# A change to a kernel

A Trainium2 kernel in Tile for eight cores. Each change is traced through the code before it is run; then its result is given, and at the end why.

## The inputs

From the reference program:

~~~python
kernel_name = 'mk_adaln_d1_jaxref_r8_ef8d47'
~~~

The reference program's inputs, by name, type and shape, before any split over the cores:

~~~text
L0_attn_x: bfloat16 [16, 256, 128]
L0_attn_inW_f: bfloat16 [512, 128]
L0_attn_convW_f: bfloat16 [256, 1, 4]
L0_attn_convB_f: bfloat16 [256]
L0_attn_xpW_f: bfloat16 [40, 256]
L0_attn_dtW_f: bfloat16 [256, 8]
L0_attn_dtB_f: bfloat16 [256]
L0_attn_Alog_f: bfloat16 [256, 16]
L0_attn_Dp_f: bfloat16 [256]
L0_attn_outW_f: bfloat16 [128, 256]
L0_attn_inW_b: bfloat16 [512, 128]
L0_attn_convW_b: bfloat16 [256, 1, 4]
L0_attn_convB_b: bfloat16 [256]
L0_attn_xpW_b: bfloat16 [40, 256]
L0_attn_dtW_b: bfloat16 [256, 8]
L0_attn_dtB_b: bfloat16 [256]
L0_attn_Alog_b: bfloat16 [256, 16]
L0_attn_Dp_b: bfloat16 [256]
L0_attn_outW_b: bfloat16 [128, 256]
L0_ffn_router_w: bfloat16 [8, 128]
L0_ffn_w1: bfloat16 [8, 128, 256]
L0_ffn_w2: bfloat16 [8, 256, 128]
L0_c: bfloat16 [16, 128]
L0_wmod: bfloat16 [128, 768]
~~~

## The kernel

This version passes the check below.

~~~python
from concourse import mybir
import concourse.bass as bass
AF = mybir.ActivationFunctionType
ALU = mybir.AluOpType
BF = mybir.dt.bfloat16
F32 = mybir.dt.float32
U32 = mybir.dt.uint32
def input_shard_spec():
    ax = ("core_a", "core_b", "hbm")
    return {"L0_attn_x": (ax, None, None), "L0_c": (ax, None)}
def kernel(tc, ins, outs):
    nc = tc.nc
    I = {k[3:]: v for k, v in ins.items()}
    out = outs[0]
    S = ("f", "b")
    W = lambda name, s: I[f"attn_{name}_{s}"]
    with tc.sbuf_pool(name="const", bufs=1) as cp, \
            tc.sbuf_pool(name="work", bufs=1) as wp, \
            tc.tile_pool(name="scratch", bufs=1, space=bass.MemoryType.DRAM) as dp, \
            tc.tile_pool(name="psum", bufs=2, space=bass.MemoryType.PSUM) as pp:
        def big(name):
            return pp.tile([128, 1024], F32, name=name, tag="big")
        def acc(name):
            return pp.tile([128, 512], F32, name=name, tag="acc")
        def misc(name):
            return pp.tile([128, 512], F32, name=name, tag="misc")
        def k1(shape, dt, name):
            return wp.tile(shape, dt, name=name, tag="k1", bufs=13)
        with tc.manual_schedule():
            body(nc, tc, I, S, W, out, cp, wp, dp, big, acc, misc, k1)
def body(nc, tc, I, S, W, out, cp, wp, dp, big, acc, misc, k1):
    crow = cp.tile([2, 128], BF, name="crow")
    rowsA = cp.tile([4, 128], BF, name="rowsA")
    rowsB = cp.tile([8, 128], BF, name="rowsB")
    x_sb = cp.tile([128, 4, 128], BF, name="x_sb")
    cw = cp.tile([128, 4, 4], BF, name="cw")
    wmod = cp.tile([128, 768], BF, name="wmod")
    al = cp.tile([128, 4, 16], BF, name="al")
    w1 = cp.tile([128, 8, 256], BF, name="w1")
    w2 = cp.tile([128, 16, 128], BF, name="w2")
    rw = cp.tile([8, 128], BF, name="rw")
    inw, xpn, dtn, own = {}, {}, {}, {}
    for s in S:
        inw[s] = k1([128, 4, 128], BF, f"inw_{s}")
        xpn[s] = cp.tile([40, 256], BF, name=f"xpn_{s}")
        dtn[s] = cp.tile([128, 2, 8], BF, name=f"dtn_{s}")
        own[s] = cp.tile([128, 256], BF, name=f"own_{s}")
    def ld_cw(eng, i):
        eng.dma_start(out=cw[:, 2 * i:2 * i + 2, :],
                      in_=W("convW", S[i])[:, :, :].rearrange("(c p) o k -> p c (o k)", p=128))
    def ld_row(eng, t, r, ap):
        eng.dma_start(out=t[r:r + 2, :], in_=ap.rearrange("(c p) -> c p", c=2))
    def ld_inw(s):
        nc.sync.dma_start(out=inw[s][:], in_=W("inW", s)[:, :].rearrange("(c p) d -> p c d", p=128))
    def ld_small(i):
        s = S[i]
        nc.sync.dma_start(out=xpn[s][:], in_=W("xpW", s)[:, :])
        nc.sync.dma_start(out=dtn[s][:], in_=W("dtW", s)[:, :].rearrange("(c p) r -> p c r", p=128))
        nc.sync.dma_start(out=al[:, 2 * i:2 * i + 2, :], in_=W("Alog", s)[:, :].rearrange("(c p) n -> p c n", p=128))
    nc.sync.dma_start(out=x_sb[:].rearrange("p (b j) d -> p b (j d)", b=2),
                      in_=I["attn_x"][:, :, :].rearrange("b (p j) d -> p b (j d)", j=2))
    nc.sync.dma_start(out=crow[:], in_=I["c"][:, :])
    ld_cw(nc.sync, 0)
    ld_inw("f")
    nc.sync.dma_start(out=wmod[:], in_=I["wmod"][:, :])
    ld_small(0)
    ld_inw("b")
    ld_cw(nc.sync, 1)
    ld_small(1)
    for r, (nm, s) in enumerate((("convB", "b"), ("dtB", "b"), ("Dp", "f"), ("Dp", "b"))):
        ld_row(nc.sync, rowsB, 2 * r, W(nm, s)[:])
    for s in S:
        nc.sync.dma_start(out=own[s][:], in_=W("outW", s)[:, :])
    nc.sync.dma_start(out=rw[:], in_=I["ffn_router_w"][:, :])
    ones = cp.tile([128, 128], F32, name="ones")
    nc.vector.memset(ones[:], 1.0)
    ident = cp.tile([128, 128], BF, name="ident")
    identf = cp.tile([128, 128], F32, name="identf")
    for t in (ident, identf):
        nc.gpsimd.affine_select(t[:], ones[:], pattern=[[1, 128]], compare_op=ALU.is_equal,
                                fill=0.0, base=0, channel_multiplier=-1)
    ld_row(nc.gpsimd, rowsA, 0, W("convB", "f")[:])
    ld_row(nc.gpsimd, rowsA, 2, W("dtB", "f")[:])
    warm = cp.tile([128, 512], BF, name="warm")
    nc.vector.memset(warm[:], 0.0)
    zs = cp.tile([128, 2, 1026], BF, name="zs")
    nc.vector.memset(zs[:], 0.0)
    hpad = cp.tile([128, 2, 262], BF, name="hpad")
    nc.vector.memset(hpad[:, :, 0:3], 0.0)
    nc.vector.memset(hpad[:, :, 259:262], 0.0)
    nhalf = cp.tile([128, 4], F32, name="nhalf")
    nc.vector.memset(nhalf[:], -0.5)
    ebase = cp.tile([128, 8], F32, name="ebase")
    nc.vector.memset(ebase[:], 2.718281828459045)
    xpT, dtT = {}, {}
    for s in S:
        xpT[s] = cp.tile([128, 2, 48], BF, name=f"xpT_{s}")
        dtT[s] = cp.tile([8, 256], BF, name=f"dtT_{s}")
        nc.vector.memset(xpT[s][:, :, 24:32], 0.0)
    pw = big("ps_warm")
    psm = pw[:, 512:536]
    def warmup(n, w=512):
        for _ in range(n):
            nc.tensor.matmul(pw[:, 0:w], lhsT=warm[:, 0:128], rhs=warm[:, 0:w], start=True, stop=True)
    warmup(5)
    diagc = {0: None, 1: None}
    for i in range(2):
        diagc[i] = wp.tile([128, 2, 4, 128], BF, name=f"diagc{i}", tag="k2", bufs=2)
    def mk_diagc(i, cs):
        for c in cs:
            nc.gpsimd.affine_select(diagc[i][:, c, :, :], cw[:, 2 * i + c, :].unsqueeze(2).to_broadcast([128, 4, 128]),
                                    pattern=[[0, 4], [1, 128]], compare_op=ALU.is_equal,
                                    fill=0.0, base=0, channel_multiplier=-1)
    csil = cp.tile([128, 2], F32, name="csil")
    ps = misc("ps_c")
    nc.tensor.matmul(ps[:, 0:2], lhsT=crow[:], rhs=ident[0:2, 0:2], start=True, stop=True)
    nc.scalar.activation(csil[:], ps[:, 0:2], AF.Silu)
    cwf = cp.tile([128, 4], F32, name="cwf")
    mk_diagc(0, (0,))
    st = wp.tile([128, 4, 6], F32, name="st")
    mv = wp.tile([128, 4, 2], F32, name="mv")
    ve = wp.tile([128, 4], F32, name="ve")
    rstd = wp.tile([128, 4], F32, name="rstd")
    cs3 = cp.tile([128, 3, 2], BF, name="cs3")
    cr = wp.tile([128, 2, 2], F32, name="cr")
    xh = wp.tile([128, 4, 128], BF, name="xh")
    def stat(j):
        nc.vector.bn_stats(st[:, j, :], x_sb[:, j, :])
    def aggr(j):
        nc.vector.bn_aggr(mv[:, j, :], st[:, j, :])
    def rstd_b(b):
        sl = slice(2 * b, 2 * b + 2)
        nc.vector.tensor_scalar_add(ve[:, sl], mv[:, sl, 1], 1e-5)
        nc.gpsimd.tensor_tensor(rstd[:, sl], ve[:, sl], nhalf[:, 0:2], ALU.pow)
    def ln_x(q):
        nc.vector.tensor_scalar(xh[:, q, :], x_sb[:, q, :], mv[:, q, 0:1], rstd[:, q:q + 1], ALU.subtract, ALU.mult)
    stat(0)
    stat(1)
    aggr(0)
    nc.vector.tensor_copy(cwf[:], cw[:, 1, :])
    for k in range(4):
        nc.scalar.activation(diagc[0][:, 1, k, :], ident[:], AF.Copy, scale=cwf[:, k:k + 1])
    aggr(1)
    nc.vector.tensor_copy(cs3[:, 0, :], csil[:])
    rstd_b(0)
    nc.vector.tensor_sub(cr[:, 0, :], csil[:], cs3[:, 0, :])
    stat(2)
    nc.vector.tensor_copy(cs3[:, 1, :], cr[:, 0, :])
    stat(3)
    nc.vector.tensor_sub(cr[:, 1, :], cr[:, 0, :], cs3[:, 1, :])
    aggr(2)
    nc.vector.tensor_copy(cs3[:, 2, :], cr[:, 1, :])
    aggr(3)
    ln_x(0)
    rstd_b(1)
    ln_x(1)
    mk_diagc(1, (0, 1))
    mod = cp.tile([128, 16], F32, name="mod")
    sc1 = cp.tile([128, 4], F32, name="sc1")
    sa = lambda b: mod[:, b:b + 1]
    sb = lambda b: mod[:, 6 + b:7 + b]
    def mod_mm(js, psm=psm):
        for j in js:
            for k in range(3):
                nc.tensor.matmul(psm[:, 2 * j:2 * j + 2], lhsT=wmod[:, 128 * j:128 * j + 128], rhs=cs3[:, k, :],
                                 start=(k == 0), stop=(k == 2))
    cxw = {}
    zwt = cp.tile([128, 2, 256], BF, name="zwt")
    zw = {s: zwt[:, i, :] for i, s in enumerate(S)}
    for s in S:
        cxw[s] = cp.tile([128, 2, 4, 128], BF, name=f"cxw_{s}")
    def prep_conv(i, c, eng):
        s = S[i]
        ps = acc("ps_cx")
        nc.tensor.matmul(ps[:], lhsT=inw[s][:, c, :], rhs=diagc[i][:, c, :, :].rearrange("p k e -> p (k e)"),
                         start=True, stop=True)
        eng(cxw[s][:, c, :, :].rearrange("p k e -> p (k e)"), ps[:])
    def prep_small(i, eng, pool):
        ps = pool("ps_xp")
        small_mm(i, ps)
        small_cp(i, eng, ps)
    def small_mm(i, ps):
        s = S[i]
        for c in range(2):
            nc.tensor.matmul(ps[:, 40 * c:40 * c + 40], lhsT=xpn[s][:, 128 * c:128 * c + 128],
                             rhs=ident[0:40, 0:40], start=True, stop=True)
        for c in range(2):
            nc.tensor.matmul(ps[0:8, 128 + 128 * c:256 + 128 * c], lhsT=dtn[s][:, c, :], rhs=ident[:],
                             start=True, stop=True)
    def small_cp(i, eng, ps):
        s = S[i]
        pv = ps[:, 0:80].rearrange("p (c e) -> p c e", c=2)
        eng(xpT[s][:, :, 0:24], pv[:, :, 0:24])
        eng(xpT[s][:, :, 32:48], pv[:, :, 24:40])
        eng(dtT[s][:], ps[0:8, 128:384])
    def ln_T(b, ps):
        for j in range(2):
            nc.tensor.matmul(ps[:, 128 * j:128 * j + 128], lhsT=xh[:, 2 * b + j, :], rhs=ident[:], start=True, stop=True)
    def ln_h(b, ps):
        nc.vector.tensor_scalar(hpad[:, b, 3:259].rearrange("p (t j) -> p j t", j=2),
                                ps[:, 0:256].rearrange("p (j t) -> p j t", j=2),
                                sc1[:, b:b + 1], sa(b), ALU.mult, ALU.add)
    vecA = mod[:, 12:16]
    vecB = cp.tile([128, 8], F32, name="vecB")
    convB = lambda i, c: vecA[:, c:c + 1] if i == 0 else vecB[:, c:c + 1]
    dtB = lambda i, c: vecA[:, 2 + c:3 + c] if i == 0 else vecB[:, 2 + c:3 + c]
    Dp = lambda i, c: vecB[:, 4 + 2 * i + c:5 + 2 * i + c]
    warmup(2)
    prep_conv(0, 0, nc.scalar.copy)
    warmup(1, 128)
    mod_mm((0, 1))
    ps0 = misc("ps_xT")
    ln_T(0, ps0)
    nc.vector.tensor_scalar_add(sc1[:, 0:2], psm[:, 2:4], 1.0)
    nc.vector.tensor_copy(mod[:, 0:4], psm[:, 0:4])
    ln_h(0, ps0)
    prep_conv(0, 1, nc.scalar.copy)
    mod_mm((2, 3, 4, 5))
    nc.tensor.matmul(psm[:, 12:16], lhsT=rowsA[:], rhs=ident[0:4, 0:4], start=True, stop=True)
    nc.scalar.copy(mod[:, 4:16], psm[:, 4:16])
    ln_x(2)
    ln_x(3)
    u, sz, delta, duT, dtt, dB, cbc, ct, Bt = {}, {}, {}, {}, {}, {}, {}, {}, {}
    for s in S:
        for c in range(2):
            u[s, c] = cp.tile([128, 512], BF, name=f"u_{s}{c}")
            delta[s, c] = cp.tile([128, 512], F32, name=f"delta_{s}{c}")
            sz[s, c] = cp.tile([128, 512], BF, name=f"sz_{s}{c}")
        dtt[s] = cp.tile([8, 512], BF, name=f"dtt_{s}")
        ct[s] = cp.tile([48, 512], BF, name=f"ct_{s}")
        Bt[s] = cp.tile([128, 4, 16], BF, name=f"Bt_{s}")
    def bsl(bs):
        return slice(256 * bs[0], 256 * bs[-1] + 256)
    def u_mm(i, c, bs, ps):
        s = S[i]
        for n, b in enumerate(bs):
            for k in range(4):
                o = k if s == "f" else 6 - k
                nc.tensor.matmul(ps[:, 256 * n:256 * n + 256], lhsT=cxw[s][:, c, k, :], rhs=hpad[:, b, o:o + 256],
                                 start=(k == 0), stop=(k == 3))
    def u_silu(i, c, bs, ps):
        nc.scalar.activation(u[S[i], c][:, bsl(bs)], ps[:, 0:256 * len(bs)], AF.Silu, bias=convB(i, c))
    def z_mm(s, c, ps):
        nc.tensor.matmul(ps[:], lhsT=zw[s][:, 128 * c:128 * c + 128], rhs=hpad[:, :, 3:259], start=True, stop=True)
    def z_silu(s, c, ps):
        nc.scalar.activation(sz[s, c][:], ps[:], AF.Silu)
    def dc_mm(s, bs, ps):
        for c in range(2):
            nc.tensor.matmul(ps[0:48, 0:256 * len(bs)], lhsT=xpT[s][:, c, :], rhs=u[s, c][:, bsl(bs)],
                             start=(c == 0), stop=(c == 1))
    def dtt_cp(s, bs, ps, eng):
        eng(dtt[s][:, bsl(bs)], ps[0:8, 0:256 * len(bs)])
    def ct_cp(s, bs, ps, eng=nc.vector.tensor_copy):
        eng(ct[s][32:48, bsl(bs)], ps[32:48, 0:256 * len(bs)])
    def c_bcast(s, b, split, mid=None):
        cd = dp.tile([16, 256], BF, name=f"cd_{s}{b}")
        nc.sync.dma_start(out=cd[:], in_=ct[s][32:48, 256 * b:256 * b + 256])
        cbc[s, b] = cp.tile([128, 16, 256], BF, name=f"cbc_{s}{b}", tag="cbc", bufs=3)
        n = 16 // split
        for g in range(split):
            nc.sync.dma_start(out=cbc[s, b][:, n * g:n * g + n, :],
                              in_=cd[n * g:n * g + n, :].unsqueeze(0).to_broadcast([128, n, 256]))
            if mid and g == 0:
                mid()
    def B_mm(s, bs, ps):
        for b in bs:
            for k in range(2):
                q = 2 * b + k
                for c in range(2):
                    nc.tensor.matmul(ps[:, 16 * q:16 * q + 16], lhsT=u[s, c][:, 128 * q:128 * q + 128],
                                     rhs=xpT[s][:, c, 8:24], start=(c == 0), stop=(c == 1))
    def B_cp(s, bs, ps, eng=nc.vector.tensor_copy):
        q = slice(2 * bs[0], 2 * bs[-1] + 2)
        eng(Bt[s][:, q, :].rearrange("p a n -> p (a n)"), ps[:, 16 * q.start:16 * q.stop])
    def B_alloc(s, b):
        for k in range(2):
            if (s, 2 * b + k) not in dB:
                dB[s, 2 * b + k] = cp.tile([128, 16, 128], BF, name=f"dB_{s}{2 * b + k}", tag="dB", bufs=6)
    def B_dma(s, b, n0, eng=nc.scalar.copy):
        B_alloc(s, b)
        for k in range(2):
            eng(zs[:, k, 0:1024].rearrange("p (n t) -> p n t", t=128)[:, :, 0], Bt[s][:, 2 * b + k, n0:n0 + 8])
        zd = [dp.tile([128, 1025], BF, name=f"zd_{s}{2 * b + k}{n0}") for k in range(2)]
        for k in range(2):
            nc.sync.dma_start(out=zd[k][:], in_=zs[:, k, 0:1025])
        return lambda: B_rd(s, b, n0, zd)
    def B_rd(s, b, n0, zd):
        for k in range(2):
            nc.sync.dma_start(out=dB[s, 2 * b + k][:, n0:n0 + 8, :].rearrange("p n t -> p (n t)"),
                              in_=zd[k][:].flatten()[0:128 * 1024].rearrange("(p f) -> p f", p=128))
    def B_diag(s, b, split, upto=None):
        B_alloc(s, b)
        n = 16 // split
        for g in range(split if upto is None else upto):
            for k in range(2):
                nc.gpsimd.affine_select(dB[s, 2 * b + k][:, n * g:n * g + n, :],
                                        Bt[s][:, 2 * b + k, n * g:n * g + n].unsqueeze(2).to_broadcast([128, n, 128]),
                                        pattern=[[0, n], [1, 128]], compare_op=ALU.is_equal,
                                        fill=0.0, base=0, channel_multiplier=-1)
    def dt_mm(s, c, bs, ps):
        nc.tensor.matmul(ps[:, 0:256 * len(bs)], lhsT=dtT[s][:, 128 * c:128 * c + 128], rhs=dtt[s][:, bsl(bs)],
                         start=True, stop=True)
    def sp_act(i, c, bs, ps):
        nc.scalar.activation(delta[S[i], c][:, bsl(bs)], ps[:, 0:256 * len(bs)], AF.Softplus, bias=dtB(i, c))
    def du_mul(s, b, cs=(0, 1), r=None):
        r = [] if r is None else r
        for c in cs:
            d = wp.tile([128, 256], BF, name=f"du{c}", tag=f"du{c}", bufs=2)
            nc.vector.tensor_mul(d[:], delta[s, c][:, 256 * b:256 * b + 256], u[s, c][:, 256 * b:256 * b + 256])
            r.append(d)
        return r
    def du_Tc(s, b, c, du, eng, ps):
        duT[s, b, c] = cp.tile([128, 2, 128], BF, name=f"duT_{s}{b}{c}")
        for k in range(2):
            nc.tensor.matmul(ps[:, 128 * k:128 * k + 128], lhsT=du[:, 128 * k:128 * k + 128], rhs=ident[:],
                             start=True, stop=True)
        eng(duT[s, b, c][:].rearrange("p a d -> p (a d)"), ps[:, 0:256])
    def du_T(s, b, du, eng, ps):
        t = cp.tile([128, 2, 2, 128], BF, name=f"duT_{s}{b}")
        for c in range(2):
            for k in range(2):
                nc.tensor.matmul(ps[:, 256 * c + 128 * k:256 * c + 128 * k + 128],
                                 lhsT=du[c][:, 128 * k:128 * k + 128], rhs=ident[:], start=True, stop=True)
            duT[s, b, c] = t[:, c, :, :]
        eng(t[:].rearrange("p c a d -> p (c a d)"), ps[:])
    A = cp.tile([128, 4, 16], F32, name="A")
    ea = wp.tile([128, 4, 16], F32, name="ea")
    A0 = cp.tile([128, 8], F32, name="A0")
    def mk_A0():
        e0 = wp.tile([128, 8], F32, name="e0")
        nc.gpsimd.tensor_tensor(e0[:], ebase[:], al[:, 0, 0:8], ALU.pow)
        nc.gpsimd.tensor_scalar(A0[:], e0[:], -1.0, None, ALU.mult)
    def mk_A():
        nc.scalar.activation(ea[:], al[:], AF.Exp)
        nc.scalar.activation(A[:], ea[:], AF.Copy, scale=-1.0)
    vcopy = nc.vector.tensor_copy
    hg = cp.tile([128, 2, 2], F32, name="hg")
    gt = wp.tile([128, 4, 2, 2], F32, name="gt")
    g_ = mod[:, 0:12].rearrange("p (h s) -> p h s", h=2)[:, :, 4:6]
    for c in range(2):
        ps = acc("ps_u")
        u_mm(0, c, (0,), ps)
        u_silu(0, c, (0,), ps)
        if c == 0:
            ps1 = misc("ps_xT")
            ln_T(1, ps1)
            nc.vector.tensor_scalar(gt[:, 0, :, :], g_, 0.0, 2.0, ALU.is_ge, ALU.mult)
            nc.vector.tensor_scalar_add(sc1[:, 2:4], mod[:, 8:10], 1.0)
            ln_h(1, ps1)
    psf = misc("ps_xp")
    small_mm(0, psf)
    nc.vector.tensor_copy(xpT["f"][:, :, 0:24], psf[:, 0:80].rearrange("p (c e) -> p c e", c=2)[:, :, 0:24])
    nc.vector.tensor_copy(xpT["f"][:, :, 32:48], psf[:, 0:80].rearrange("p (c e) -> p c e", c=2)[:, :, 24:40])
    vcopy(dtT["f"][:], psf[0:8, 128:384])
    nc.vector.tensor_scalar_add(gt[:, 1, :, :], gt[:, 0, :, :], -1.0)
    mk_A0()
    psu = [acc("ps_u1"), acc("ps_u1")]
    for c in range(2):
        u_mm(0, c, (1,), psu[c])
    psb = misc("ps_B")
    B_mm("f", (0,), psb)
    B_cp("f", (0,), psb)
    nc.vector.tensor_mul(gt[:, 2, :, :], g_, gt[:, 1, :, :])
    B_diag("f", 0, 4)
    for c in range(2):
        u_silu(0, c, (1,), psu[c])
    psd0 = misc("ps_dc")
    dc_mm("f", (0,), psd0)
    dtt_cp("f", (0,), psd0, vcopy)
    nc.vector.scalar_tensor_tensor(gt[:, 3, :, :], gt[:, 2, :, :], 0.25, gt[:, 1, :, :], ALU.max, ALU.mult)
    psc = [acc("ps_cxb"), acc("ps_cxb")]
    def cxb_mm(c):
        nc.tensor.matmul(psc[c][:], lhsT=inw["b"][:, c, :], rhs=diagc[1][:, c, :, :].rearrange("p k e -> p (k e)"),
                         start=True, stop=True)
    def cxb_cp(c):
        vcopy(cxw["b"][:, c, :, :].rearrange("p k e -> p (k e)"), psc[c][:])
    cxb_mm(0)
    psd1 = misc("ps_dc")
    dc_mm("f", (1,), psd1)
    dtt_cp("f", (1,), psd1, vcopy)
    ct_cp("f", (0,), psd0)
    c_bcast("f", 0, 4)
    nc.vector.tensor_scalar_mul(hg[:], gt[:, 3, :, :], 0.5)
    cxb_mm(1)
    cxb_cp(0)
    pst = [big("ps_dt"), misc("ps_dt")]
    for c in range(2):
        dt_mm("f", c, (0, 1), pst[c])
        sp_act(0, c, (0, 1), pst[c])
    psb = misc("ps_B")
    B_mm("f", (1,), psb)
    ct_cp("f", (1,), psd1)
    du0 = du_mul("f", 0, (0,))
    B_cp("f", (1,), psb)
    rd = B_dma("f", 1, 8, vcopy)
    du_Tc("f", 0, 0, du0[0], vcopy, acc("ps_duT"))
    cxb_cp(1)
    c_bcast("f", 1, 4)
    rd()
    du1 = du_mul("f", 1, (0,))
    groups = [(i, c, g) for i in range(2) for c in range(2) for g in range(4)]
    SEQ = [(0, 0), (1, 0), (0, 1), (1, 1), (2, 0), (3, 0), (2, 1), (3, 1), (4, 0), (5, 0), (4, 1), (5, 1), (6, 0), (7, 0)]
    SEQ += [(q, 0) for q in range(8, 16)] + [(q, 1) for q in (6, 7)] + [(q, 1) for q in range(8, 16)]
    last = len(SEQ) - 1
    ON_DVE = {21, 31}
    NOW = {21, 31}
    dA, pbs, hs, hcs, yps, yg = {}, {}, {}, {}, {}, {}
    dgD = cp.tile([128, 4, 128], BF, name="dgD")
    halves = []
    def exps(q, bs, ks=range(4)):
        i, c, g = groups[q]
        s = S[i]
        if (q, bs[0]) not in dA:
            if len(bs) == 2:
                t = wp.tile([128, 2, 4, 256], F32, name="dA", tag="dA", bufs=6)
            else:
                if not halves:
                    p = wp.tile([128, 2, 4, 256], F32, name="dA", tag="dA", bufs=6)
                    halves.extend([p[:, 0:1, :, :], p[:, 1:2, :, :]])
                t = halves.pop(0)
            rc = 0 if s == "f" else 255
            nc.vector.memset(t[:, :, :, rc:rc + 1], 0.0)
            for n, b in enumerate(bs):
                dA[q, b] = t[:, n, :, :]
            dA["t", q, bs[0]] = t
        t = dA["t", q, bs[0]]
        lo = 1 if s == "f" else 0
        src = delta[s, c][:].rearrange("p (b t) -> p b t", b=2)
        for k in ks:
            nc.scalar.activation(t[:, :, k, lo:lo + 255], src[:, bs[0]:bs[-1] + 1, lo:lo + 255], AF.Exp,
                                 scale=A0[:, 4 * g + k:4 * g + k + 1] if q < 2 else
                                 A[:, 2 * i + c, 4 * g + k:4 * g + k + 1])
    def dbu(k):
        q, b = SEQ[k]
        i, c, g = groups[q]
        s = S[i]
        pb = big("ps_dbu")
        pbs[k] = pb
        pv = pb[:].rearrange("p (n t) -> p n t", n=4)
        for h in range(2):
            for k_ in range(2):
                nc.tensor.matmul(pv[:, 2 * h:2 * h + 2, 128 * k_:128 * k_ + 128],
                                 lhsT=duT[s, b, c][:, k_, :],
                                 rhs=dB[s, 2 * b + k_][:, 4 * g + 2 * h:4 * g + 2 * h + 2, :], start=True, stop=True)
    def scan(k):
        q, b = SEQ[k]
        s = S[groups[q][0]]
        pb = pbs[k]
        h_ = wp.tile([128, 1024], BF, name="h_", tag="h_", bufs=3)
        hs[k] = h_
        a_ = dA[q, b].rearrange("p n t -> p (n t)")
        nsp = 4 if k in (0, 1, 12, 13, 14) else 1
        for m in range(nsp):
            sl = slice(1024 // nsp * m, 1024 // nsp * (m + 1))
            if s == "f":
                nc.vector.tensor_tensor_scan(h_[:, sl], a_[:, sl], pb[:, sl], 0.0, ALU.mult, ALU.add)
            else:
                nc.vector.tensor_tensor_scan(h_[:, sl][:, ::-1], a_[:, sl][:, ::-1], pb[:, sl][:, ::-1], 0.0,
                                             ALU.mult, ALU.add)
    def hc(k):
        q, b = SEQ[k]
        i, c, g = groups[q]
        hcs[k] = wp.tile([128, 1024], BF, name="hc", tag="hc", bufs=4)
        eng = nc.vector if k in ON_DVE else nc.gpsimd
        cv = cbc[S[i], b][:, 4 * g:4 * g + 4, :].rearrange("p n t -> p (n t)")
        for sl in ((slice(0, 512), slice(512, 1024)) if k == 31 else (slice(0, 1024),)):
            eng.tensor_mul(hcs[k][:, sl], hs[k][:, sl], cv[:, sl])
    def yacc(k):
        q, b = SEQ[k]
        i, c, g = groups[q]
        both = (i, c) == (0, 0)
        return (i, c, 0 if both else b), 256 * b if both else 0
    def ysum(k):
        q, b = SEQ[k]
        i, c, g = groups[q]
        key, o = yacc(k)
        if key not in yps:
            yps[key] = acc("ps_y")
            n = 512 if (i, c) == (0, 0) else 256
            nc.tensor.matmul(yps[key][:, 0:n], lhsT=dgD[:, 2 * i + c, :], rhs=u[S[i], c][:, 256 * key[2]:256 * key[2] + n],
                             start=True, stop=False)
        y = yps[key][:, o:o + 256]
        for _ in range(2 if k < last - 3 else 0):
            nc.tensor.matmul(y, lhsT=ident[:], rhs=warm[:, 0:256], start=False, stop=False)
        for m in range(4):
            nc.tensor.matmul(y, lhsT=ident[:], rhs=hcs[k][:, 256 * m:256 * m + 256],
                             start=False, stop=(g == 3 and m == 3 and ((i, c) != (0, 0) or b == 1)))
    def ygate(k):
        q, b = SEQ[k]
        i, c, g = groups[q]
        if g == 3:
            key, o = yacc(k)
            yg[b, i, c] = wp.tile([128, 256], BF, name=f"yg{b}{i}{c}")
            nc.vector.tensor_mul(yg[b, i, c][:], yps[key][:, o:o + 256], sz[S[i], c][:, 256 * b:256 * b + 256])
    exps(0, (0,))
    dbu(0)
    exps(1, (0,))
    psw = misc("ps_duT")
    nc.tensor.matmul(psw[:, 400:408], lhsT=rowsB[:], rhs=ident[0:8, 0:8], start=True, stop=True)
    du_Tc("f", 1, 0, du1[0], nc.scalar.copy, psw)
    B_diag("f", 1, 4, 2)
    exps(0, (1,))
    nc.scalar.copy(vecB[:], psw[:, 400:408])
    exps(1, (1,))
    mk_A()
    exps(2, (0, 1))
    dga = cp.tile([128, 2, 128], BF, name="dga")
    owT = wp.tile([128, 2, 2, 2, 128], BF, name="owT", tag="k2", bufs=2)
    gbb = cp.tile([128, 2, 128], F32, name="gbb")
    rhg = cp.tile([128, 1], F32, name="rhg")
    hgx = cp.tile([128, 2], F32, name="hgx")
    dgr = cp.tile([128, 2, 128], BF, name="dgr")
    rT = cp.tile([128, 8], F32, name="rT")
    iota8 = cp.tile([128, 8], U32, name="iota8")
    rcn = cp.tile([128, 16], F32, name="rcn")
    cenb = cp.tile([128, 128], BF, name="cenb")
    xT1 = cp.tile([128, 256], BF, name="xT1")
    owTc = cp.tile([128, 2, 2, 128], BF, name="owTc")
    epsc = cp.tile([128, 1], F32, name="epsc")
    dum = cp.tile([128, 2], F32, name="dum")
    def bg_r1():
        cen = k1([128, 128], F32, "cen")
        r1 = wp.tile([128, 16], F32, name="r1")
        nc.gpsimd.tensor_scalar(cen[:], identf[:], -1.0 / 128, None, ALU.add)
        nc.gpsimd.tensor_scalar(r1[:, 0:8], rT[:], sc1[:, 3:4], None, ALU.mult)
        nc.gpsimd.tensor_scalar(r1[:, 8:16], rT[:], sb(1), None, ALU.mult)
        nc.gpsimd.memset(epsc[:], 1e-5)
        dgc = k1([128, 128], BF, "dgc")
        nc.gpsimd.tensor_scalar(dgc[:], cen[:], hg[:, 0, 1:2], None, ALU.mult)
        nc.gpsimd.tensor_scalar(cenb[:], ident[:], -1.0 / 128, None, ALU.add)
        nc.gpsimd.tensor_sub(dgr[:, 1, :], keep["dg"][:, 2, :], dgr[:, 0, :])
        keep["r"] = (cen, r1, dgc)
    def bg_router():
        cen, r1, dgc = keep["r"]
        ps = misc("ps_rc")
        nc.tensor.matmul(ps[:, 0:8], lhsT=cen[:], rhs=r1[:, 0:8], start=True, stop=True)
        nc.tensor.matmul(ps[:, 8:16], lhsT=ones[:], rhs=r1[:, 8:16], start=True, stop=True)
        for j in range(2):
            nc.tensor.matmul(ps[:, 128 + 128 * j:256 + 128 * j], lhsT=x_sb[:, 2 + j, :], rhs=ident[:], start=True, stop=True)
        nc.scalar.copy(rcn[:], ps[:, 0:16])
        nc.scalar.copy(xT1[:], ps[:, 128:384])
        ps = misc("ps_owc")
        for i, c in units:
            nc.tensor.matmul(ps[:, 256 * i + 128 * c:256 * i + 128 * c + 128], lhsT=own[S[i]][:, 128 * c:128 * c + 128],
                             rhs=dgc[:], start=True, stop=True)
        nc.scalar.copy(owTc[:].rearrange("p i c o -> p (i c o)"), ps[:])
    def bg_gates():
        nc.vector.reciprocal(rhg[:], hg[:, 1, 1:2])
        nc.gpsimd.tensor_copy(hgx[:, 0:1], hg[:, 0, 0:1])
        nc.gpsimd.tensor_mul(hgx[:, 1:2], hg[:, 0, 1:2], rhg[:])
        nc.gpsimd.affine_select(dga[:], hgx[:].unsqueeze(2).to_broadcast([128, 2, 128]),
                                pattern=[[0, 2], [1, 128]], compare_op=ALU.is_equal,
                                fill=0.0, base=0, channel_multiplier=-1)
        nc.gpsimd.iota(iota8[:], pattern=[[1, 8]], base=0, channel_multiplier=0, allow_small_or_imprecise_dtypes=True)
    def bg_ow(i):
        ps = misc("ps_ow")
        for c in range(2):
            nc.tensor.matmul(ps[:, 256 * c:256 * c + 256], lhsT=own[S[i]][:, 128 * c:128 * c + 128],
                             rhs=dga[:].rearrange("p b o -> p (b o)"), start=True, stop=True)
        nc.scalar.copy(owT[:, :, i, :, :].rearrange("p b c o -> p c b o"),
                       ps[:].rearrange("p (c b o) -> p c b o", c=2, b=2))
    def bg_dg():
        keep["dg"] = wp.tile([128, 3, 128], F32, name="dg", tag="k2", bufs=2)
        for b in range(3):
            nc.scalar.activation(keep["dg"][:, b, :], identf[:], AF.Copy, scale=hg[:, 1, b:b + 1] if b < 2 else rhg[:])
    def bg_gb():
        dg = keep["dg"]
        ps = misc("ps_gb")
        nc.tensor.matmul(ps[:, 0:256], lhsT=ones[:], rhs=dg[:, 0:2, :].rearrange("p b o -> p (b o)"), start=True, stop=True)
        nc.tensor.matmul(ps[:, 384:392], lhsT=rw[:], rhs=ident[0:8, 0:8], start=True, stop=True)
        nc.scalar.copy(gbb[:].rearrange("p b o -> p (b o)"), ps[:, 0:256])
        nc.scalar.copy(dgr[:, 0, :], dg[:, 2, :])
        nc.scalar.copy(rT[:], ps[:, 384:392])
    T = {0: {}, 1: {}}
    units = [(i, c) for i in range(2) for c in range(2)]
    def t_o(b, units, ps):
        for j in range(2):
            if units[0] == (0, 0):
                nc.tensor.matmul(ps[j][:, 0:128], lhsT=ident[:], rhs=x_sb[:, 2 * b + j, :], start=True, stop=False)
            for i, c in units:
                nc.tensor.matmul(ps[j][:, 0:128], lhsT=yg[b, i, c][:].rearrange("p (t j) -> p j t", j=2)[:, j, :],
                                 rhs=owT[:, b, i, c, :], start=False, stop=((i, c) == (1, 1)))
    def t_oC(units, ps):
        for j in range(2):
            if units[0] == (0, 0):
                nc.tensor.matmul(ps[j][:, 0:128], lhsT=xT1[:, 128 * j:128 * j + 128], rhs=cenb[:], start=True, stop=False)
            for i, c in units:
                nc.tensor.matmul(ps[j][:, 0:128], lhsT=yg[1, i, c][:].rearrange("p (t j) -> p j t", j=2)[:, j, :],
                                 rhs=owTc[:, i, c, :], start=False, stop=((i, c) == (1, 1)))
    def t_oR(us):
        ps = T[1]["ps_f"]
        for j in range(2):
            o = ps[:, 128 * j:128 * j + 128]
            if us[0] == (0, 0):
                for h in range(2):
                    nc.tensor.matmul(o, lhsT=xT1[:, 128 * j:128 * j + 128], rhs=dgr[:, h, :],
                                     start=(j == 0 and h == 0), stop=False)
            for i, c in us:
                nc.tensor.matmul(o, lhsT=yg[1, i, c][:].rearrange("p (t j) -> p j t", j=2)[:, j, :],
                                 rhs=owT[:, 1, i, c, :], start=False, stop=False)
    def t_oT():
        bt = T[1]["bt"]
        for j in range(2):
            nc.tensor.matmul(bt[:, 128 * j:128 * j + 128], lhsT=x_sb[:, 2 + j, :], rhs=ident[:], start=(j == 0), stop=False)
        for i, c in units:
            nc.tensor.matmul(bt[:, 0:256], lhsT=owTc[:, i, c, :], rhs=yg[1, i, c][:].rearrange("p (t j) -> p j t", j=2),
                             start=False, stop=((i, c) == (1, 1)))
    def t_x1(b, ps):
        t = T[b]
        rs2 = t["rs2"] = wp.tile([128, 2], F32, name=f"rs2_{b}")
        if b == 0:
            st2 = wp.tile([128, 2, 6], F32, name=f"st2_{b}")
            mv2 = t["mv2"] = wp.tile([128, 2, 2], F32, name=f"mv2_{b}")
            ve2 = wp.tile([128, 2], F32, name=f"ve2_{b}")
            for j in range(2):
                nc.vector.bn_stats(st2[:, j, :], ps[j][:, 0:128])
            for j in range(2):
                nc.vector.bn_aggr(mv2[:, j, :], st2[:, j, :])
            nc.vector.tensor_scalar_add(ve2[:], mv2[:, :, 1], 1e-5)
            nc.gpsimd.tensor_tensor(rs2[:], ve2[:], nhalf[:, 0:2], ALU.pow)
            x1 = t["x1"] = k1([128, 2, 128], F32, f"x1_{b}")
            for j in range(2):
                nc.scalar.copy(x1[:, j, :], ps[j][:, 0:128])
            t_xh2(b)
            return
        ss = wp.tile([128, 4], F32, name="ss2")
        sd2 = wp.tile([128, 2], F32, name="sd2")
        psc = t["psc"]
        sq = k1([128, 2, 128], F32, "sq")
        for j in range(2):
            nc.scalar.activation(sq[:, j, :], psc[j][:, 0:128], AF.Square, scale=128.0 ** -0.5, accum_out=ss[:, j:j + 1])
        nc.scalar.activation(sd2[:], ss[:, 0:2], AF.Sqrt, bias=epsc[:])
        t["xT"] = k1([128, 256], F32, "x1T")
        nc.scalar.copy(t["xT"][:], t["bt"][:, 0:256])
        nc.scalar.activation(dum[:, 1:2], epsc[:], AF.Gelu)
        nc.vector.reciprocal(rs2[:], sd2[:])
        xhb = t["xhb"] = k1([128, 2, 128], BF, "xhb")
        for j in range(2):
            nc.vector.tensor_scalar(xhb[:, j, :], psc[j][:, 0:128], rs2[:, j:j + 1], None, ALU.mult)
    def t_xh2(b):
        t = T[b]
        xh2 = t["xh2"] = k1([128, 2, 128], F32, f"xh2_{b}")
        for j in range(2):
            nc.gpsimd.tensor_scalar(xh2[:, j, :], t["x1"][:, j, :], t["mv2"][:, j, 0:1], t["rs2"][:, j:j + 1],
                                    ALU.subtract, ALU.mult)
    def t_h2(b):
        t = T[b]
        h2 = t["h2"] = wp.tile([128, 256], BF, name=f"h2_{b}")
        if b == 0:
            ps = [misc("ps_hT"), misc("ps_hT")]
            h2f = t["h2f"] = k1([128, 256], F32, f"h2f_{b}")
            for j in range(2):
                nc.tensor.transpose(ps[j][:, 0:128], t["xh2"][:, j, :], identf[:])
            for o in (h2, h2f):
                for j in range(2):
                    nc.scalar.activation(o[:, 128 * j:128 * j + 128], ps[j][:, 0:128], AF.Identity,
                                         scale=sc1[:, 2 + b:3 + b], bias=sb(b))
        else:
            ps = misc("ps_hT")
            for j in range(2):
                nc.tensor.matmul(ps[:, 128 * j:128 * j + 128], lhsT=t["xhb"][:, j, :], rhs=ident[:], start=True, stop=True)
            nc.vector.tensor_scalar(h2[:], ps[:, 0:256], sc1[:, 2 + b:3 + b], sb(b), ALU.mult, ALU.add)
        t["gl"] = {}
        t["oe"] = wp.tile([128, 4, 2, 2, 128], BF, name=f"oe_{b}", tag="oe", bufs=1)
    def t_router(b):
        t = T[b]
        lg = t["lg"] = wp.tile([128, 2, 8], F32, name=f"lg_{b}")
        if b == 0:
            ps = misc("ps_r")
            xT, r = t["h2f"], rT[:]
        else:
            ps, r = t["bt"][:, 256:512], rcn[:, 0:8]
            xT = t["xT"]
        for j in range(2):
            nc.tensor.matmul(ps[:, 8 * j:8 * j + 8], lhsT=xT[:, 128 * j:128 * j + 128], rhs=r, start=True, stop=True)
        if b == 0:
            nc.scalar.copy(lg[:].rearrange("p j e -> p (j e)"), ps[:, 0:16])
        t["ps_r"] = ps
    def t_logits():
        t = T[1]
        for j in range(2):
            nc.vector.scalar_tensor_tensor(t["lg"][:, j, :], t["ps_r"][:, 8 * j:8 * j + 8], t["rs2"][:, j:j + 1],
                                           rcn[:, 8:16], ALU.mult, ALU.add)
    def t_e1_mm(b, e, ps):
        for c in range(2):
            nc.tensor.matmul(ps[:, 256 * c:256 * c + 256], lhsT=w1[:, e, 128 * c:128 * c + 128], rhs=T[b]["h2"][:],
                             start=True, stop=True)
    def t_gelu(b, e, ps):
        gl = T[b]["gl"][e] = k1([128, 2, 256], BF, "gl")
        nc.scalar.activation(gl[:].rearrange("p c t -> p (c t)"), ps[:, 0:512], AF.Gelu)
    def t_e1(b, e):
        ps = misc("ps_e1")
        t_e1_mm(b, e, ps)
        t_gelu(b, e, ps)
    def t_e1p(e):
        t = big("ps_e1")
        for i in range(2):
            t_e1_mm(1, e + i, t[:, 512 * i:512 * i + 512])
        return t[:, 0:512], t[:, 512:1024]
    def t_tanh(b, th, dd):
        nc.scalar.activation(th[:], dd[:], AF.Tanh, scale=0.5)
    def t_top(b, part):
        t = T[b]
        lg = t["lg"]
        if part == 0:
            t["mx"] = wp.tile([128, 2, 8], F32, name=f"mx_{b}")
            for j in range(2):
                nc.vector.max(t["mx"][:, j, :], lg[:, j, :])
        mx = t["mx"]
        if part == 1:
            ix = t["ix"] = wp.tile([128, 2, 8], U32, name=f"ix_{b}")
            dd = t["dd"] = wp.tile([128, 2], F32, name=f"dd_{b}")
            th = t["th"] = wp.tile([128, 2], F32, name=f"th_{b}")
            nc.vector.tensor_sub(dd[:], mx[:, :, 0], mx[:, :, 1])
            if b == 0:
                t_tanh(b, th, dd)
            for j in range(2):
                nc.vector.max_index(ix[:, j, :], mx[:, j, :], lg[:, j, :])
        if part == 2:
            oh = wp.tile([128, 2, 2, 8], F32, name=f"oh_{b}")
            nc.vector.tensor_tensor(oh[:], iota8[:].unsqueeze(1).unsqueeze(1).to_broadcast([128, 2, 2, 8]),
                                    t["ix"][:, :, 0:2].unsqueeze(3).to_broadcast([128, 2, 2, 8]), ALU.is_equal)
            sd = t["sd"] = wp.tile([128, 2, 2, 8], F32, name=f"sd_{b}")
            nc.vector.tensor_add(sd[:, 0, :, :], oh[:, :, 0, :], oh[:, :, 1, :])
            nc.vector.tensor_sub(sd[:, 1, :, :], oh[:, :, 0, :], oh[:, :, 1, :])
    def t_we(b):
        t = T[b]
        we = t["we"] = wp.tile([128, 2, 8], F32, name=f"we_{b}")
        for j in range(2):
            nc.vector.scalar_tensor_tensor(we[:, j, :], t["sd"][:, 1, j, :], t["th"][:, j:j + 1], t["sd"][:, 0, j, :],
                                           ALU.mult, ALU.add)
    def t_e2_mm(b, p, es, ps):
        t = T[b]
        for e in es:
            for j in range(2):
                o = 256 * j + 128 * e
                for c in range(2):
                    nc.tensor.matmul(ps[:, o:o + 128], lhsT=t["gl"][2 * p + e][:, c, 128 * j:128 * j + 128],
                                     rhs=w2[:, 2 * (2 * p + e) + c, :], start=(c == 0), stop=(c == 1))
    def t_oe(b, p, es, ps, act):
        t = T[b]
        if act:
            for e in es:
                for j in range(2):
                    nc.scalar.activation(t["oe"][:, p, e, j, :], ps[:, 256 * j + 128 * e:256 * j + 128 * e + 128],
                                         AF.Copy, scale=t["we"][:, j, 2 * p + e:2 * p + e + 1])
        else:
            sl, n = slice(es[0], es[-1] + 1), len(es)
            nc.vector.tensor_mul(t["oe"][:, p, sl, :, :].rearrange("p e j d -> p j e d"),
                                 ps[:, 0:512].rearrange("p (j e d) -> p j e d", j=2, e=2)[:, :, sl, :],
                                 t["we"][:, :, 2 * p + es[0]:2 * p + es[-1] + 1].unsqueeze(3).to_broadcast([128, 2, n, 128]))
    def t_e2(b, p, es=(0, 1), alloc=misc):
        ps = alloc("ps_e2")
        t_e2_mm(b, p, es, ps)
        t_oe(b, p, es, ps, b == 0)
    def t_sum(b, p, es=(0, 1)):
        t = T[b]
        if p == 0 and b == 0:
            t["ps_f"] = acc("ps_f")
        for e in es:
            nc.tensor.matmul(t["ps_f"][:, 0:256], lhsT=ident[:], rhs=t["oe"][:, p, e, :, :],
                             start=(b == 0 and p == 0 and e == 0), stop=(p == 3 and e == 1))
    def tail_warm(n):
        for _ in range(n):
            nc.tensor.matmul(T[1]["bt"][:, 512:1024], lhsT=warm[:, 0:128], rhs=warm[:], start=True, stop=True)
    def t_ft(b):
        t = T[b]
        t["ft"] = k1([128, 2, 128], F32, f"ft_{b}")
        nc.vector.tensor_mul(t["ft"][:], t["ps_f"][:, 0:256].rearrange("p (j d) -> p j d", j=2),
                             gbb[:, b, :].unsqueeze(1).to_broadcast([128, 2, 128]))
    def t_mine(b):
        t = T[b]
        mine = t["mine"] = wp.tile([128, 256], BF, name=f"mine_{b}")
        psv = t["ps_f"][:, 0:256].rearrange("p (j d) -> p j d", j=2)
        gv = gbb[:, b, :].unsqueeze(1).to_broadcast([128, 2, 128])
        if b == 1:
            nc.vector.tensor_mul(mine[:].rearrange("p (j d) -> p j d", j=2), psv, gv)
            return
        nc.vector.tensor_add(mine[:], t["ft"][:].rearrange("p j d -> p (j d)"), t["x1"][:].rearrange("p j d -> p (j d)"))
    def t_out(b, parts):
        mine = T[b]["mine"]
        every = wp.tile([128, 8, 256], BF, name=f"every{b}")
        n = 128 // parts
        sl = [slice(n * g, n * g + n) for g in range(parts)]
        with tc.collective(replica_groups=[list(range(8))], shared_outs=[every[:]], sems=parts) as cc:
            for g in range(parts):
                cc.remote_dma_broadcast_einops(every[sl[g]], mine[sl[g]], remote_sem=cc.sems[g],
                                               repeat="R p f -> S p R f")
            for g in range(parts):
                cc.wait_inc(cc.sems[g], 16, acquire=[every[sl[g]]])
        for g in range(parts):
            (nc.sync, nc.scalar)[g % 2].dma_start(out=out[:, :, :].rearrange("(r b) (p j) d -> b p r (j d)", b=2, j=2)[b, sl[g]],
                              in_=every[sl[g]])
    keep = {}
    tailE = [(q, (0,)) for q in range(9, 16)] + [(q, (1,)) for q in (6, 7)] + [(q, (1,)) for q in range(8, 16)]
    def nextE():
        exps(*tailE.pop(0))
    def zs_(s):
        for c in range(2):
            ps = misc("ps_z")
            z_mm(s, c, ps)
            z_silu(s, c, ps)
    def slot_pe(k):
        if k == 0:
            nc.gpsimd.affine_select(dgD[:], vecB[:, 4:8].unsqueeze(2).to_broadcast([128, 4, 128]),
                                    pattern=[[0, 4], [1, 128]], compare_op=ALU.is_equal,
                                    fill=0.0, base=0, channel_multiplier=-1)
            bg_gates()
        elif k == 1:
            du_mul("f", 0, (1,), keep.setdefault("duc1", []))
            du_mul("f", 1, (1,), keep["duc1"])
        elif k == 2:
            exps(3, (0, 1))
            exps(4, (0, 1))
        elif k == 3:
            ps = misc("ps_duT")
            t = cp.tile([128, 2, 2, 128], BF, name="duT_fc1")
            for b in range(2):
                for k_ in range(2):
                    nc.tensor.matmul(ps[:, 256 * b + 128 * k_:256 * b + 128 * k_ + 128],
                                     lhsT=keep["duc1"][b][:, 128 * k_:128 * k_ + 128], rhs=ident[:], start=True, stop=True)
                duT["f", b, 1] = t[:, b, :, :]
            nc.scalar.copy(t[:].rearrange("p b a d -> p (b a d)"), ps[:])
        elif k == 4:
            psz = misc("ps_zw")
            for i, s in enumerate(S):
                for c in range(2):
                    nc.tensor.matmul(psz[:, 256 * i + 128 * c:256 * i + 128 * c + 128], lhsT=inw[s][:, 2 + c, :],
                                     rhs=ident[:], start=True, stop=True)
            nc.scalar.copy(zwt[:].rearrange("p s e -> p (s e)"), psz[:])
        elif k == 6:
            nc.sync.dma_start(out=w1[:], in_=I["ffn_w1"][:, :, :].rearrange("e d f -> d e f"))
            nc.sync.dma_start(out=w2[:], in_=I["ffn_w2"][:, :, :].rearrange("e (c p) d -> p (e c) d", p=128))
            keep["u0"] = misc("ps_u")
            u_mm(1, 0, (0, 1), keep["u0"])
        elif k == 7:
            keep["u1"] = misc("ps_u")
            u_mm(1, 1, (0, 1), keep["u1"])
            for c in range(2):
                u_silu(1, c, (0, 1), keep[f"u{c}"])
        elif k == 8:
            zs_("f")
        elif k == 9:
            keep["rd"] = B_dma("b", 0, 8)
        elif k == 10:
            B_diag("b", 0, 4, 2)
        elif k == 11:
            exps(6, (0,))
            keep["du"] = du_mul("b", 0)
        elif k == 12:
            exps(7, (0,))
            du_T("b", 0, keep["du"], nc.scalar.copy, misc("ps_duT"))
            B_dma("b", 1, 0)()
            exps(8, (0,))
            nextE()
        elif k == 15:
            keep["du"] = du_mul("b", 1)
        elif k == 16:
            B_dma("b", 1, 8)()
            du_T("b", 1, keep["du"], nc.scalar.copy, misc("ps_duT"))
            c_bcast("b", 1, 1)
        elif k == 17:
            bg_ow(0)
            bg_dg()
        elif k == 18:
            bg_ow(1)
        elif k == 19:
            bg_gb()
        elif k == 21:
            bg_r1()
        elif k == 22:
            bg_router()
        elif k == 23:
            nextE()
            pso = [misc("ps_o"), misc("ps_o")]
            t_o(0, units, pso)
            t_x1(0, pso)
        elif k == 25:
            t_h2(0)
        elif k == 26:
            t_router(0)
        elif k == 27:
            t_top(0, 0)
        elif k == 28:
            t_top(0, 1)
        elif k == 29:
            t_top(0, 2)
        elif k == 30:
            t_we(0)
        elif k == 31:
            t_e2(0, 0)
            nc.scalar.activation(dum[:, 0:1], epsc[:], AF.Sqrt)
            t_e2(0, 1)
            keep["e2"] = [acc("ps_e2"), misc("ps_e2")]
            t_e2_mm(0, 2, (0, 1), keep["e2"][0])
        if 27 <= k <= 30:
            t_e1(0, 2 * k - 54)
            t_e1(0, 2 * k - 53)
        if k in (13, 14, 24):
            nextE()
        if 13 <= k and tailE and k != 23:
            nextE()
    last = len(SEQ) - 1
    gate_at = {5: 10, 7: 10}
    for k in range(len(SEQ)):
        if k < last:
            dbu(k + 1)
        if k == 6:
            psw = misc("ps_w")
            small_mm(1, psw)
            small_cp(1, nc.scalar.copy, psw)
            exps(5, (0, 1))
        if k == 9:
            zs_("b")
            keep["dc"] = misc("ps_dc")
            dc_mm("b", (0, 1), keep["dc"])
            dtt_cp("b", (0, 1), keep["dc"], nc.scalar.copy)
            keep["B"] = misc("ps_B")
            B_mm("b", (0, 1), keep["B"])
            B_cp("b", (0, 1), keep["B"], nc.scalar.copy)
        if k == 10:
            keep["dt"] = []
            for c in range(2):
                if c == 1:
                    scan(k)
                    ct_cp("b", (0, 1), keep["dc"], vcopy)
                    c_bcast("b", 0, 2, keep["rd"])
                ps = misc("ps_dt")
                dt_mm("b", c, (0, 1), ps)
                sp_act(1, c, (0, 1), ps)
            ysum(k - 2)
        elif k >= 2 and k - 2 not in NOW:
            ysum(k - 2)
        if k - 1 in NOW:
            ysum(k - 1)
        if k != 10:
            scan(k)
        if k in NOW or k not in ON_DVE:
            hc(k)
        if k >= 1 and k - 1 in ON_DVE and k - 1 not in NOW:
            hc(k - 1)
        for m in range(k):
            if k == gate_at.get(m, m + (1 if m in NOW else 2)):
                ygate(m)
        slot_pe(k)
    pc = big("ps_oc")
    psc = T[1]["psc"] = [pc[:, 0:512], pc[:, 512:1024]]
    t_oC(units[:3], psc)
    t_e2_mm(0, 3, (0, 1), keep["e2"][1])
    ysum(last - 1)
    ysum(last)
    pf = big("ps_f")
    T[1]["ps_f"], T[1]["bt"] = pf[:, 0:512], pf[:, 512:1024]
    t_oR(units[:3])
    t_oe(0, 2, (0, 1), keep["e2"][0], False)
    ygate(last)
    t_oC(units[3:], psc)
    t_oT()
    t_oR(units[3:])
    t_oe(0, 3, (0, 1), keep["e2"][1], False)
    t_x1(1, None)
    t_sum(0, 0)
    t_sum(0, 1)
    t_router(1)
    t_h2(1)
    t_sum(0, 2)
    t_sum(0, 3)
    pe = t_e1p(0)
    t_gelu(1, 0, pe[0])
    t_gelu(1, 1, pe[1])
    pa = acc("ps_e1")
    t_e1_mm(1, 2, pa)
    pm = misc("ps_e1")
    t_e1_mm(1, 3, pm)
    t_ft(0)
    t_mine(0)
    t_logits()
    t_top(1, 0)
    t_top(1, 1)
    t_tanh(1, T[1]["th"], T[1]["dd"])
    t_gelu(1, 2, pa)
    t_top(1, 2)
    t_we(1)
    t_gelu(1, 3, pm)
    p01 = misc("ps_e2")
    t_e2_mm(1, 0, (0,), p01)
    for i in range(2):
        t_e1_mm(1, 4 + i, pe[i])
    t_e2_mm(1, 0, (1,), p01)
    t_oe(1, 0, (0, 1), p01, False)
    for i in range(2):
        t_gelu(1, 4 + i, pe[i])
    t_e1_mm(1, 6, pa)
    t_gelu(1, 6, pa)
    p23 = acc("ps_e2")
    t_e2(1, 1, (0, 1), lambda _: p23)
    t_e1_mm(1, 7, pm)
    t_gelu(1, 7, pm)
    t_e2(1, 2, (0,), lambda _: p01)
    t_e2(1, 2, (1,), lambda _: pe[0])
    t_sum(1, 0)
    t_e2(1, 3, (0,), lambda _: p23)
    t_sum(1, 1, (0,))
    t_e2(1, 3, (1,), lambda _: pa)
    t_sum(1, 1, (1,))
    t_sum(1, 2)
    t_sum(1, 3)
    t_out(0, 1)
    t_mine(1)
    t_out(1, 4)
~~~

## The check

Each version is built for the chip and then run in the instruction-level simulator with its race detector on. The run must end, and the outputs must be finite and agree with the reference within bounds. A version can fail by a data race, a semaphore race, a deadlock, NaN or inf, wrong values, a read of memory that it has not written, or a refusal by the build. The simulator fills memory that was never written with NaN and refuses most reads of bytes that still belong to an earlier tile. Tile gives a tile its slot at its first write; tiles of one tag take their slots in the order in which the code first writes them, while other ready work may be reordered; a deadlock over slots is found when the kernel is built. The race detector takes semaphore waits and drains, with what follows from them, as order. Queue order serves between TensorE's matmuls and transposes, except in the row-tile case below; on another engine it does not order a compute instruction's write after an earlier compute instruction's read, whatever the distance. It also counts as data races, when nothing orders them, two engines on one PSUM bank and 32-partition quadrant, reads included; two matmuls from different row tiles of one tiling mode into one bank and quadrant; and two Pool instructions in which different Q7 cores both read or both write the same 16 partitions, the cores being counted from each operand's start partition. A wait on an engine's compute instruction covers its earlier compute instructions. Most reads of SBUF or PSUM bytes last written under another tensor's name are refused, padding included.

## Change 1, to the kernel above

~~~diff
--- before.py
+++ after.py
@@ -302,11 +302,11 @@
                          start=True, stop=True)
     def sp_act(i, c, bs, ps):
         nc.scalar.activation(delta[S[i], c][:, bsl(bs)], ps[:, 0:256 * len(bs)], AF.Softplus, bias=dtB(i, c))
-    def du_mul(s, b, cs=(0, 1), r=None):
+    def du_mul(s, b, cs=(0, 1), r=None, eng=nc.vector):
         r = [] if r is None else r
         for c in cs:
             d = wp.tile([128, 256], BF, name=f"du{c}", tag=f"du{c}", bufs=2)
-            nc.vector.tensor_mul(d[:], delta[s, c][:, 256 * b:256 * b + 256], u[s, c][:, 256 * b:256 * b + 256])
+            eng.tensor_mul(d[:], delta[s, c][:, 256 * b:256 * b + 256], u[s, c][:, 256 * b:256 * b + 256])
             r.append(d)
         return r
     def du_Tc(s, b, c, du, eng, ps):
@@ -616,7 +616,7 @@
                 nc.vector.bn_stats(st2[:, j, :], ps[j][:, 0:128])
             for j in range(2):
                 nc.vector.bn_aggr(mv2[:, j, :], st2[:, j, :])
-            nc.vector.tensor_scalar_add(ve2[:], mv2[:, :, 1], 1e-5)
+            nc.gpsimd.tensor_scalar(ve2[:], mv2[:, :, 1], 1e-5, None, ALU.add)
             nc.gpsimd.tensor_tensor(rs2[:], ve2[:], nhalf[:, 0:2], ALU.pow)
             x1 = t["x1"] = k1([128, 2, 128], F32, f"x1_{b}")
             for j in range(2):
@@ -718,14 +718,19 @@
                 nc.vector.max_index(ix[:, j, :], mx[:, j, :], lg[:, j, :])
         if part == 2:
             oh = wp.tile([128, 2, 2, 8], F32, name=f"oh_{b}")
-            nc.vector.tensor_tensor(oh[:], iota8[:].unsqueeze(1).unsqueeze(1).to_broadcast([128, 2, 2, 8]),
-                                    t["ix"][:, :, 0:2].unsqueeze(3).to_broadcast([128, 2, 2, 8]), ALU.is_equal)
+            eng = nc.gpsimd if b == 0 else nc.vector
+            eng.tensor_tensor(oh[:], iota8[:].unsqueeze(1).unsqueeze(1).to_broadcast([128, 2, 2, 8]),
+                              t["ix"][:, :, 0:2].unsqueeze(3).to_broadcast([128, 2, 2, 8]), ALU.is_equal)
             sd = t["sd"] = wp.tile([128, 2, 2, 8], F32, name=f"sd_{b}")
-            nc.vector.tensor_add(sd[:, 0, :, :], oh[:, :, 0, :], oh[:, :, 1, :])
-            nc.vector.tensor_sub(sd[:, 1, :, :], oh[:, :, 0, :], oh[:, :, 1, :])
+            eng.tensor_add(sd[:, 0, :, :], oh[:, :, 0, :], oh[:, :, 1, :])
+            eng.tensor_sub(sd[:, 1, :, :], oh[:, :, 0, :], oh[:, :, 1, :])
     def t_we(b):
         t = T[b]
         we = t["we"] = wp.tile([128, 2, 8], F32, name=f"we_{b}")
+        if b == 0:
+            nc.gpsimd.tensor_mul(we[:], t["sd"][:, 1, :, :], t["th"][:].unsqueeze(2).to_broadcast([128, 2, 8]))
+            nc.gpsimd.tensor_add(we[:], we[:], t["sd"][:, 0, :, :])
+            return
         for j in range(2):
             nc.vector.scalar_tensor_tensor(we[:, j, :], t["sd"][:, 1, j, :], t["th"][:, j:j + 1], t["sd"][:, 0, j, :],
                                            ALU.mult, ALU.add)
@@ -780,8 +785,8 @@
     def t_out(b, parts):
         mine = T[b]["mine"]
         every = wp.tile([128, 8, 256], BF, name=f"every{b}")
-        n = 128 // parts
-        sl = [slice(n * g, n * g + n) for g in range(parts)]
+        cuts = [0, 128] if parts == 1 else [0, 40, 80, 112, 128]
+        sl = [slice(a, b_) for a, b_ in zip(cuts, cuts[1:])]
         with tc.collective(replica_groups=[list(range(8))], shared_outs=[every[:]], sems=parts) as cc:
             for g in range(parts):
                 cc.remote_dma_broadcast_einops(every[sl[g]], mine[sl[g]], remote_sem=cc.sems[g],
@@ -854,12 +859,12 @@
             exps(8, (0,))
             nextE()
         elif k == 15:
-            keep["du"] = du_mul("b", 1)
+            keep["du"] = du_mul("b", 1, eng=nc.gpsimd)
         elif k == 16:
             B_dma("b", 1, 8)()
-            du_T("b", 1, keep["du"], nc.scalar.copy, misc("ps_duT"))
             c_bcast("b", 1, 1)
         elif k == 17:
+            du_T("b", 1, keep["du"], nc.scalar.copy, misc("ps_duT"))
             bg_ow(0)
             bg_dg()
         elif k == 18:
~~~

### Trace

1. The hunks, in order.
 - `du_mul` gains `eng=nc.vector`; `d` comes from tags `du0` and `du1`, two slots each, [128, 256] BF.
 - `t_x1(0)`: `ve2` [128, 2] F32 moves from Vector to Pool.
 - `t_top(b, 2)`: `oh` and `sd` go to Pool for b=0; b=1 stays on Vector.
 - `t_we(0)`: two Pool instructions over [128, 2, 8] replace two Vector ones.
 - `t_out`: four parts become 0:40, 40:80, 80:112, 112:128; one part stays 0:128.
 - k=15 calls `du_mul("b", 1, eng=nc.gpsimd)`; `du_T("b", 1, ...)`, with its `misc` PSUM tile, moves from k=16 to k=17.

2. The `du` slots. Writers of tag `du0` in order: f/0 and f/1 (before the loop), b/0 (k=11), b/1 (k=15). Tag `du1`: f/0 and f/1 (k=1), b/0 (k=11), b/1 (k=15). The fourth tile reuses the second one's slot. Does anything still read it? `du_Tc("f", 1, 0, du1[0], ...)` runs before the loop, and k=3 reads `keep["duc1"][1]`. Both are TensorE reads traced long before k=15, and Tile makes the Pool write wait for the release. `keep["du"]` was last assigned at k=11 and read at k=12, so overwriting it at k=15 loses nothing.

3. Operands of the moved multiply. `delta["b", c]` is F32 SBUF, written by `sp_act(1, c, (0, 1), ps)` at k=10, both batch halves. `u["b", c]` is BF SBUF, written at k=7. The output is SBUF BF. No operand is in PSUM, which the Trainium skill's PSUM page bars to GpSimd. All start at partition 0 with 128 partitions, so each Q7 core keeps to its own 16.

4. Is `duT["b", 1, c]` ready by name and data before its first reader? `SEQ` has 14 entries, then (8..15, 0) at 14..21, (6,1) and (7,1) at 22 and 23, then (8..15, 1) at 24..31. Groups 8 and up are i=1, so the first use is k=24, issued by `dbu(k + 1)` in iteration 23. The new definition at k=17 is six iterations earlier. It closes there.

5. PSUM order of the moved transpose. In iteration 16 no other `misc` remains: `B_dma` and `c_bcast` take none. In iteration 17 come `dbu(18)` (tag `big`), `ysum(15)` (tag `acc`), then `ps_duT`, then `ps_ow`. `du_T` fills columns 0:512 of one bank and `nc.scalar.copy` evacuates it. `bg_ow(0)` takes the second slot, and `bg_ow(1)` at k=18 waits for the first's copy, already ahead of it on ScalarE. The order of first writes agrees with the order in the code.

6. Can the new Pool producer form a cycle? TensorE at `du_T` in iteration 17 waits for the Pool multiply of iteration 15. That multiply stands behind `hc(15)`. `hc(15)` needs `hs[15]`, the slot of `hcs[11]`, and `cbc` data. `hcs[11]` is released by `ysum(11)` in iteration 13. `scan(15)` needs `dbu(15)`, issued in iteration 14. All are ahead of iteration 17's `du_T` on TensorE. ScalarE's copy then waits for TensorE only. No edge runs back from iteration 17 to the multiply.

7. `B_dma("b", 1, 8)` and `c_bcast("b", 1, 1)` touch `Bt`, `zs`, `zd`, `dB`, `ct`, `cd` and `cbc`; none overlaps `du_T`'s operands. Swapping their order against `du_T` changes no value.

8. `ve2` on Pool. `nc.gpsimd.tensor_scalar(ve2[:], mv2[:, :, 1], 1e-5, None, ALU.add)` has the same form as the working `cen` instruction with `ALU.add`. `mv2` is F32 SBUF, written for both j by `bn_aggr` before it. The following `pow` reads `ve2` on the same partitions and thus the same cores; the GPSIMD page's stale-read warning concerns partitions that a different core wrote. Tile also tracks the read-after-write dependency. The old `pow` already made Pool wait for Vector, so no new cross-engine edge direction arises.

9. `oh` on Pool. Inputs are `iota8` and `ix`, both U32 in SBUF; output F32, comparison `is_equal`. Is that legal there? The values are 0..7, exact in fp32, and the GPSIMD page says its ordinary elementwise path computes in fp32. `ALU.is_equal` appears on Pool inside `affine_select`, which is not the same instruction, so a builder restriction on this operand mix is not excluded; the Trainium skill does not say of one. The patterns are three free dims, [2, 2, 8], with step-0 broadcasts, unchanged in shape. `iota8` is written by `nc.gpsimd.iota` at k=0, all 128 partitions, and `ix` by `max_index` at k=28 in both j. For b=1 `eng` is Vector, the old instructions.

10. Does `sd` keep its meaning? `sd[:, 0]` is the sum of the one-hots and `sd[:, 1]` the difference, both [128, 2, 8] over (j, e). In `t_we(0)`, `th[:].unsqueeze(2).to_broadcast([128, 2, 8])` gives th[j] for every e. The first instruction writes all of `we` with difference times th, the second adds the sum in place. That equals the old `(sd1 * th) + sd0`, at most a rounding apart. The in-place add has identical in and out patterns, so no element is read after its own overwrite by another.

11. Readers of `we`: ScalarE `t_oe(0, 0/1)` at k=31 as `scale`, and Vector `t_oe(0, 2/3)` after the loop. Both come after Pool's write in the code. Cycle check: Pool's `t_we` follows `hc(30)`, which needs `scan(30)` and the slot of `hcs[26]`, released by `ysum(26)` in iteration 28. Tanh was issued at k=28. ScalarE waits for `we` only at k=31, behind everything Pool needs. No cycle.

12. `t_out(1, 4)`. `cuts` yields four slices of 40, 40, 32 and 16 partitions; they cover 128 without overlap, and `sems=4` matches `range(parts)`. `t_out(0, 1)` gives one slice. `every[sl[g]]`, `mine[sl[g]]` and the output's `[b, sl[g]]` all use the same slice, so shapes agree at [n, 8, 256].

13. Does `cc.wait_inc(cc.sems[g], 16, ...)` still match? The old code waited for 16 both at 128 partitions and at 32, so the count does not scale with rows. But 40 is not a multiple of 16. For ordinary DMAs the DMA page states that the increment totals 16 whatever the engine count (40 partitions give k=10, the sequencer posting the rest). How `remote_dma_broadcast_einops` splits is not printed; eight senders adding 2 each would fit 16, and all cuts are multiples of 8. No printed line makes the count shape-dependent. Start partitions 40, 80 and 112 concern DMAs only, where no compute start-quadrant rule applies.

14. The race side of `t_out`: each output DMA reads `every[sl[g]]`, acquired under its own semaphore; slices are disjoint, so the uneven sizes mix no semaphores. `mine` is written whole by Vector beforehand.

15. Weighing. No step produced a fault. The remaining doubts are the U32 compare on Pool (a build refusal) and the 40-row remote broadcast against the fixed 16. The riskiest new access is the TensorE read of Pool-written `du` at k=17, closed by Tile's dependency on `eng.tensor_mul(d[:], ...)` and the first use of `duT` in iteration 23. The forecast is a pass.

Verdict before the run: it passes the check (chance of passing: 82 in 100).

### Result

The version was refused by the build.

~~~text
AssertionError: tensor_tensor on nc.gpsimd: is_equal with in0 dt.uint32, in1 dt.uint32 and out dt.float32 has no Pool-engine datapath: with a floating-point out the Pool engine runs only pow, or add, subtract and mult on floating-point inputs (neuron-cc: NCC_IBIR766 "the Pool engine only supports pow/add/subtract/mult for float TensorTensor", or NCC_IXCG966 / NCC_IXCG083 when in0 is a 32- or 64-bit integer); use nc.vector.tensor_tensor
~~~

## Trying a fix

Step 9 raised this restriction: for b=0, `eng` sends `oh`'s `is_equal`, with dt.uint32 in0 and in1 (`iota8`, `ix`) and dt.float32 out, to nc.gpsimd. The compare must return to Vector; the F32 add and subtract into `sd` may stay on Pool. No other moved line compares or reads integers.

~~~diff
--- before.py
+++ after.py
@@ -720,6 +720,6 @@
             oh = wp.tile([128, 2, 2, 8], F32, name=f"oh_{b}")
             eng = nc.gpsimd if b == 0 else nc.vector
-            eng.tensor_tensor(oh[:], iota8[:].unsqueeze(1).unsqueeze(1).to_broadcast([128, 2, 2, 8]),
-                              t["ix"][:, :, 0:2].unsqueeze(3).to_broadcast([128, 2, 2, 8]), ALU.is_equal)
+            nc.vector.tensor_tensor(oh[:], iota8[:].unsqueeze(1).unsqueeze(1).to_broadcast([128, 2, 2, 8]),
+                                    t["ix"][:, :, 0:2].unsqueeze(3).to_broadcast([128, 2, 2, 8]), ALU.is_equal)
             sd = t["sd"] = wp.tile([128, 2, 2, 8], F32, name=f"sd_{b}")
             eng.tensor_add(sd[:, 0, :, :], oh[:, :, 0, :], oh[:, :, 1, :])
~~~

The compare regains its original engine and operands. Pool then reads F32 `oh` through add and subtract, which the message allows. The new edge from Vector to Pool at k=29 points forward and closes no cycle, and no tile is added. The refusal may have hidden a second one, most likely in the 40-row remote broadcasts that start at partitions 40 and 80, but nothing printed forbids them. Chance of passing: 83 in 100.

The patched version passed the check.

The run confirms that the build accepts the patched version and that its outputs agree in the simulator; it was not run on a chip. The patch cures the fault and gives up one Pool instruction for b=0. The forecast's "40-row remote broadcasts that start at partitions 40 and 80" is false: the 40-row slices start at 0 and 40, and 80:112 has 32 rows. No hunk was tested alone.

## Why change 1 failed

The rule comes from the message: a Pool `tensor_tensor` with a floating-point output may only be pow, or add, subtract and mult on floating-point inputs. A compare is outside that list, and so are add, subtract and mult on integer inputs. No schedule, slot or semaphore is involved. In the kernel before the change the compare stood on `nc.vector` for both values of `b`, and that protected it.

On a chip. The build refuses this version, so no program exists and nothing reaches a chip.

The trace in hindsight. Step 9 is where the check fell short. It asked "Is that legal there?" and answered first with value arithmetic: "The values are 0..7, exact in fp32". Exactness does not show that the engine has the operation. It then cited `ALU.is_equal` inside `affine_select`, conceded that this is another instruction, and so named the doubt without settling it. Step 15 listed the doubt and still forecast a pass.

The printed code held a hint, not the rule: the Pool `tensor_tensor` calls of the kernel before the change use `ALU.pow`, and its other two-input Pool calls are `tensor_mul` and `tensor_sub`; none compares, and none takes integer inputs. The integer add of which the Trainium skill's GPSIMD page speaks has all three operands of one 32-bit integer dtype, and is no compare into float.

Step 12 gives the shape [n, 8, 256] to all three slices; `mine[sl[g]]` is [n, 256], and `repeat=` places it in one of the eight blocks of every receiver. The cuts still agree.

Step 13 left the 16 half-open. It is eight senders adding 2 each to a receiver's semaphore, whatever the row count. The patched version keeps those cuts and passed.

To carry over. When a `tensor_tensor` moves from Vector to Pool, check its ALU operation together with all three dtypes: with a float output, the message allows only pow, or add, subtract and mult on float inputs, so a `tensor_tensor` with a uint32 `is_equal` into float32 must stay on Vector.
